# A change to a kernel

A Trainium2 kernel in Tile for eight cores. Each change is traced through the code before it is run; then its result is given, and at the end why.

## The inputs

From the reference program:

~~~python
kernel_name = 'mk_macaron_d1_jaxref_r8_ad4abf'
_drawn_inputs = setup_float32
def setup_float32(seed: int=0):
    np.random.seed(seed)
    _w = jnp.asarray
    def _L0_attn_setup():
        import jax, jax.numpy as jnp
        import numpy as np
        B, N, D = (4, 512, 128)
        EPS = 1e-05
        key = jax.random.key(0)
        kx, kq, kk, kv, ka, kg, ko = jax.random.split(key, 7)
        s = D ** (-0.5)
        return {'x': jax.random.normal(kx, (B, N, D), dtype=jnp.float32), 'gamma': jnp.ones((D,), dtype=jnp.float32), 'wq': jax.random.normal(kq, (D, D), dtype=jnp.float32) * s, 'wk': jax.random.normal(kk, (D, D), dtype=jnp.float32) * s, 'wv': jax.random.normal(kv, (D, D), dtype=jnp.float32) * s, 'wa': jax.random.normal(ka, (D, 2 * D), dtype=jnp.float32) * s, 'wg': jax.random.normal(kg, (D, D), dtype=jnp.float32) * s, 'wo': jax.random.normal(ko, (D, D), dtype=jnp.float32) * s}
    _L0_attn_in = _L0_attn_setup()
    def _L0_ffn_setup():
        import jax, jax.numpy as jnp
        import numpy as np
        B, S, D, E, H = (2, 128, 128, 16, 256)
        TOP_K = 2
        TEMP = 1.0
        key = jax.random.key(0)
        ks = jax.random.split(key, 4)
        sc_d = 1.0 / np.sqrt(D)
        sc_h = 1.0 / np.sqrt(H)
        return {'x': jax.random.normal(ks[0], (B, S, D), dtype=jnp.float32), 'Wr': jax.random.normal(ks[1], (D, E), dtype=jnp.float32) * sc_d, 'br': jnp.zeros((E,), dtype=jnp.float32), 'W1': jax.random.normal(ks[2], (E, D, H), dtype=jnp.float32) * sc_d, 'b1': jnp.zeros((E, H), dtype=jnp.float32), 'W2': jax.random.normal(ks[3], (E, H, D), dtype=jnp.float32) * sc_h, 'b2': jnp.zeros((E, D), dtype=jnp.float32)}
    _L0_ffn_in = _L0_ffn_setup()
    _d = {'L0_attn_x': _L0_attn_in['x'], 'L0_attn_gamma': _L0_attn_in['gamma'], 'L0_attn_wq': _L0_attn_in['wq'], 'L0_attn_wk': _L0_attn_in['wk'], 'L0_attn_wv': _L0_attn_in['wv'], 'L0_attn_wa': _L0_attn_in['wa'], 'L0_attn_wg': _L0_attn_in['wg'], 'L0_attn_wo': _L0_attn_in['wo'], 'L0_ffn_Wr': _L0_ffn_in['Wr'], 'L0_ffn_br': _L0_ffn_in['br'], 'L0_ffn_W1': _L0_ffn_in['W1'], 'L0_ffn_b1': _L0_ffn_in['b1'], 'L0_ffn_W2': _L0_ffn_in['W2'], 'L0_ffn_b2': _L0_ffn_in['b2']}
    _x0 = _d['L0_attn_x']
    _d['L0_attn_x'] = jax.random.normal(jax.random.fold_in(jax.random.key(0), 1), (32, 256, 128), dtype=_x0.dtype)
    del _x0
    return _d
def setup_float32(seed=0):
    import zlib
    import numpy as np
    out = dict(_drawn_inputs(seed))
    spreads = {'L0_attn_gamma': (1.0, 0.2),
     'L0_ffn_br': (0.0, 0.1),
     'L0_ffn_b1': (0.0, 0.1),
     'L0_ffn_b2': (0.0, 0.1)}
    factors = {}
    for name, (base, spread) in spreads.items():
        noise = np.random.default_rng([zlib.crc32(name.encode()), seed]).standard_normal(out[name].shape)
        drawn = base * np.exp(spread * noise) if base else spread * noise
        out[name] = jnp.asarray(drawn.astype(out[name].dtype))
    for name, factor in factors.items():
        out[name] = (out[name] * factor).astype(out[name].dtype)
    return out
def setup_inputs():
    return {k: jnp.asarray(v).astype(jnp.bfloat16) for k, v in setup_float32(0).items()}
~~~

## The kernel

This version passes the check below.

~~~python
import math
import concourse.bass as bass
import concourse.tile as tile
from concourse import mybir
from concourse.kernels.custom_comms.mesh import tile_mesh_allgather_device
F32 = mybir.dt.float32
BF = mybir.dt.bfloat16
U32 = mybir.dt.uint32
ACT = mybir.ActivationFunctionType
OP = mybir.AluOpType
ET = mybir.EngineType
D = 128
E = 16
NU = 4
T = 256
NT = T // 128
NP = E // 2
ALPHA = 0.25
MAGIC = 12582912.0
def input_shard_spec():
    return {"L0_attn_x": (("core_a", "core_b", "hbm"), None, None)}
def kernel(tc, ins, outs):
    nc = tc.nc
    x_in = ins["L0_attn_x"]
    out = outs[0]
    V, S, G, PE = nc.vector, nc.scalar, nc.gpsimd, nc.tensor
    from contextlib import ExitStack
    with ExitStack() as ctx:
        const = ctx.enter_context(tc.sbuf_pool(name="const", bufs=1))
        work = ctx.enter_context(tc.sbuf_pool(name="work", bufs=1))
        hpool = ctx.enter_context(tc.sbuf_pool(name="hpool", bufs=9))
        dram = ctx.enter_context(tc.tile_pool(name="dram", bufs=1, space=bass.MemoryType.DRAM))
        ph = ctx.enter_context(tc.psum_pool(name="ph", bufs=2))
        py = ctx.enter_context(tc.psum_pool(name="py", bufs=1))
        pm = ctx.enter_context(tc.psum_pool(name="pm", bufs=1))
        ctx.enter_context(tc.manual_schedule(engines={ET.Activation}))
        xtok = const.tile([128, NU, NT, D], BF, name="xtok")
        xflat = x_in[:, :, :].flatten().rearrange("(u p t d) -> p u t d", u=NU, p=128, t=NT)
        W1r = const.tile([128, E, 256], BF, name="W1r")
        W1 = const.tile([128, E, 256], BF, name="W1")
        W2 = const.tile([128, E * 2, D], BF, name="W2")
        w1v = ins["L0_ffn_W1"][:, :, :].rearrange("e d h -> d e h")
        w2v = ins["L0_ffn_W2"][:, :, :].rearrange("e (c h) o -> h (e c) o", c=2)
        wr_t = const.tile([128, E], BF, name="wr_t")
        br_t = const.tile([128, E], BF, name="br_t")
        b1_t = const.tile([1, E * 256], BF, name="b1_t")
        b2_t = const.tile([E, D], BF, name="b2_t")
        wa_raw = const.tile([128, 6, D], BF, name="wa_raw")
        wo_raw = const.tile([128, D], BF, name="wo_raw")
        gam = const.tile([128, 1], BF, name="gam")
        nc.sync.dma_start(out=xtok[:, 0], in_=xflat[:, 0])
        nc.scalar.dma_start(out=wr_t[:], in_=ins["L0_ffn_Wr"][:, :])
        nc.sync.dma_start(out=W1r[:, 0:4], in_=w1v[:, 0:4])
        nc.scalar.dma_start(out=b1_t[:], in_=ins["L0_ffn_b1"][:, :].rearrange("e h -> (e h)").unsqueeze(0))
        nc.scalar.dma_start(out=br_t[:], in_=ins["L0_ffn_br"][:].unsqueeze(0).to_broadcast([128, E]))
        nc.sync.dma_start(out=W1r[:, 4:10], in_=w1v[:, 4:10])
        nc.sync.dma_start(out=xtok[:, 1:4], in_=xflat[:, 1:4])
        nc.sync.dma_start(out=W1r[:, 10:16], in_=w1v[:, 10:16])
        nc.scalar.dma_start(out=b2_t[:], in_=ins["L0_ffn_b2"][:, :])
        nc.sync.dma_start(out=W2[:, 0:8], in_=w2v[:, 0:8])
        nc.sync.dma_start(out=W2[:, 8:20], in_=w2v[:, 8:20])
        nc.sync.dma_start(out=W2[:, 20:32], in_=w2v[:, 20:32])
        for i, nm in enumerate(("wq", "wk", "wv", "wg")):
            nc.sync.dma_start(out=wa_raw[:, i], in_=ins["L0_attn_" + nm][:, :])
        nc.sync.dma_start(out=wa_raw[:, 4:6], in_=ins["L0_attn_wa"][:, :].rearrange("d (c o) -> d c o", c=2))
        nc.sync.dma_start(out=wo_raw[:], in_=ins["L0_attn_wo"][:, :])
        nc.sync.dma_start(out=gam[:], in_=ins["L0_attn_gamma"][:].unsqueeze(1))
        S.preload_act_table_set("gelu_and_others")
        ident = const.tile([128, 128], BF, name="ident")
        onesb = const.tile([128, 128], BF, name="onesb")
        V.memset(onesb[:], 1.0)
        G.affine_select(out=ident[:], in_=onesb[:], compare_op=OP.is_equal, fill=0.0, base=0,
                        pattern=[[-1, 128]], channel_multiplier=1)
        idx_t = const.tile([128, E], F32, name="idx_t")
        G.iota(idx_t[:], pattern=[[1, E]], base=0, channel_multiplier=0, allow_small_or_imprecise_dtypes=True)
        o128 = const.tile([128, 1], BF, name="o128")
        V.memset(o128[:], 1.0 / 128)
        mhalf = const.tile([128, NT], F32, name="mhalf")
        V.memset(mhalf[:], -0.5)
        halfpi = const.tile([128, 1], F32, name="halfpi")
        V.memset(halfpi[:], math.pi / 2)
        inva = const.tile([1, 128], BF, name="inva")
        V.memset(inva[:], 1.0 / (128 * ALPHA))
        Cm = const.tile([128, 128], BF, name="Cm")
        V.tensor_scalar(out=Cm[:], in0=ident[:], scalar1=-1.0 / 128, scalar2=None, op0=OP.add)
        brp = const.tile([128, E], F32, name="brp")
        G.tensor_scalar(out=brp[:], in0=idx_t[:], scalar1=-2e-6, scalar2=None, op0=OP.mult)
        G.tensor_tensor(out=brp[:], in0=brp[:], in1=br_t[:], op=OP.add)
        wc32 = const.tile([128, E], F32, name="wc32")
        wchi = const.tile([128, E], BF, name="wchi")
        wclo = const.tile([128, E], BF, name="wclo")
        wa = const.tile([128, 6, D], BF, name="wa")
        wo = const.tile([128, D], BF, name="wo")
        gam32 = const.tile([128, 1], F32, name="gam32")
        scr = dram.tile([2, NU, E, T], BF, name="scr")
        free = ["pm0", "pm1", "pm2"]
        uid = [0]
        def acq():
            while not free:
                yield
            return free.pop(0)
        def ps(slot, shape, dt=F32):
            uid[0] += 1
            return pm.tile(shape, dt, name=f"{slot}_{uid[0]}", tag=slot)
        def wt(nm, u, dt=F32, shape=None):
            uid[0] += 1
            return work.tile(shape or [128, T], dt, name=f"{nm}_{u}_{uid[0]}", tag=f"{nm}{u}")
        def prep_attn():
            G.tensor_copy(out=gam32[:], in_=gam[:])
            G.tensor_scalar(out=wa[:], in0=wa_raw[:], scalar1=gam32[:], scalar2=None, op0=OP.mult)
            G.tensor_scalar(out=wo[:], in0=wo_raw[:], scalar1=0.5, scalar2=None, op0=OP.mult)
        def prep_router():
            s = free.pop(0)
            pwc = ps(s, [128, E])
            PE.matmul(pwc[:], lhsT=Cm[:], rhs=wr_t[:], start=True, stop=True)
            V.tensor_copy(out=wc32[:], in_=pwc[:])
            free.append(s)
            V.tensor_copy(out=wchi[:], in_=wc32[:])
            V.tensor_tensor(out=wclo[:], in0=wc32[:], in1=wchi[:], op=OP.subtract)
        def fold_w1(g):
            s = yield from acq()
            pw = ps(s, [128, 2, 256])
            pwf = pw[:].rearrange("p e h -> p (e h)")
            PE.matmul(pwf, lhsT=Cm[:], rhs=W1r[:, 2 * g:2 * g + 2].rearrange("p e h -> p (e h)"), start=True, stop=False)
            PE.matmul(pwf, lhsT=inva[:], rhs=b1_t[:, 512 * g:512 * g + 512], start=False, stop=True)
            yield
            if g % 2 == 0:
                S.copy(out=W1[:, 2 * g:2 * g + 2], in_=pw[:])
            else:
                V.tensor_copy(out=W1[:, 2 * g:2 * g + 2], in_=pw[:])
            free.append(s)
        def center(xb, u):
            s = yield from acq()
            pc = ps(s, [128, T])
            PE.matmul(pc[:], lhsT=Cm[:], rhs=xb, start=True, stop=True)
            yield
            xcb = wt("xcb", u, BF)
            S.copy(out=xcb[:], in_=pc[:])
            free.append(s)
            yield
            sq = wt("sq", u, BF)
            V.tensor_tensor(out=sq[:], in0=xcb[:], in1=xcb[:], op=OP.mult)
            yield
            return xcb, sq
        def spread(scale, xcb, u):
            dg = wt("dg", u, BF, [128, NT, 128])
            for t in range(NT):
                V.tensor_scalar(out=dg[:, t], in0=ident[:], scalar1=scale[:, t:t + 1], scalar2=None, op0=OP.mult)
            yield
            s = yield from acq()
            pb = ps(s, [128, T])
            PE.matmul(pb[:], lhsT=onesb[:], rhs=dg[:].rearrange("p t k -> p (t k)"), start=True, stop=True)
            yield
            xn = wt("xn", u, BF)
            V.tensor_tensor(out=xn[:], in0=xcb[:], in1=pb[:], op=OP.mult)
            free.append(s)
            return xn
        ready = {}
        def moe_pre(u, layer, xT, xhi):
            xcb, sq = yield from center(xhi, u)
            s = yield from acq()
            pst = ps(s, [128, NT, 32])
            for t in range(NT):
                cs = slice(128 * t, 128 * t + 128)
                if layer == 1:
                    PE.matmul(pst[:, t, :E], lhsT=xhi[:, cs], rhs=wchi[:], start=True, stop=False)
                    PE.matmul(pst[:, t, :E], lhsT=xhi[:, cs], rhs=wclo[:], start=False, stop=True)
                else:
                    PE.matmul(pst[:, t, :E], lhsT=xT[:, cs], rhs=wc32[:], start=True, stop=True)
                PE.matmul(pst[:, t, E:E + 1], lhsT=sq[:, cs], rhs=o128[:], start=True, stop=True)
            yield
            pss = wt("pss", u, F32, [128, NT, E + 1])
            V.tensor_copy(out=pss[:], in_=pst[:, :, :E + 1])
            free.append(s)
            ve = wt("ve", u, F32, [128, NT])
            V.tensor_scalar(out=ve[:], in0=pss[:, :, E], scalar1=1e-5, scalar2=None, op0=OP.add)
            yield
            rs = wt("rs", u, F32, [128, NT])
            G.tensor_tensor(out=rs[:], in0=ve[:], in1=mhalf[:], op=OP.pow)
            yield
            xn0 = yield from spread(rs, xcb, u)
            xn = wt("xs", u, BF)
            V.tensor_scalar(out=xn[:], in0=xn0[:], scalar1=ALPHA, scalar2=None, op0=OP.add)
            ready[(layer, u)] = xn
            yield
            bc = lambda a: a.unsqueeze(2).to_broadcast([128, NT, E])
            lg = wt("lg", u, F32, [128, NT, E])
            V.tensor_tensor(out=lg[:], in0=pss[:, :, :E], in1=bc(rs[:]), op=OP.mult)
            V.tensor_tensor(out=lg[:], in0=lg[:], in1=brp[:].unsqueeze(1).to_broadcast([128, NT, E]), op=OP.add)
            t8 = wt("t8", u, F32, [128, NT, 8])
            for t in range(NT):
                V.max(out=t8[:, t], in_=lg[:, t])
            yield
            dl = wt("dl", u, F32, [128, NT])
            V.tensor_tensor(out=dl[:], in0=t8[:, :, 0], in1=t8[:, :, 1], op=OP.subtract)
            c1 = wt("c1", u, F32, [128, NT, E])
            c2 = wt("c2", u, F32, [128, NT, E])
            V.tensor_tensor(out=c1[:], in0=lg[:], in1=bc(t8[:, :, 0]), op=OP.is_ge)
            V.tensor_tensor(out=c2[:], in0=lg[:], in1=bc(t8[:, :, 1]), op=OP.is_ge)
            yield
            th = wt("th", u, F32, [128, NT])
            S.activation(out=th[:], in_=dl[:], func=ACT.Tanh, scale=0.5)
            yield
            w2h = wt("w2h", u, F32, [128, NT])
            V.tensor_scalar(out=w2h[:], in0=th[:], scalar1=-0.5, scalar2=0.5, op0=OP.mult, op1=OP.add)
            V.tensor_tensor(out=c1[:], in0=c1[:], in1=bc(th[:]), op=OP.mult)
            V.tensor_tensor(out=c1[:], in0=c1[:], in1=bc(w2h[:]), op=OP.add)
            cb = wt("cb", u, BF, [128, NT, E])
            V.tensor_tensor(out=cb[:], in0=c1[:], in1=c2[:], op=OP.mult)
            yield
            s = yield from acq()
            pct = ps(s, [E, T], BF)
            for t in range(NT):
                PE.transpose(pct[:, 128 * t:128 * t + 128], cb[:, t], ident[:])
            yield
            cT = wt("cT", u, BF, [E, T])
            V.tensor_copy(out=cT[:], in_=pct[:])
            free.append(s)
            nc.sync.dma_start(out=scr[layer // 2, u], in_=cT[:])
            B = wt("B", u, BF, [128, E, T])
            for q in range(2):
                es = slice(8 * q, 8 * q + 8)
                nc.sync.dma_start(out=B[:, es], in_=scr[layer // 2, u, es].unsqueeze(0).to_broadcast([128, 8, T]))
            ready[(layer, u, "B")] = (cT, B)
        xTs = {}
        def pre1(u):
            s = yield from acq()
            pt = ps(s, [128, NT, 128], BF)
            for t in range(NT):
                PE.transpose(pt[:, t], xtok[:, u, t], ident[:])
            yield
            xT = wt("xT", u, BF)
            V.tensor_copy(out=xT[:].rearrange("d (p t) -> d t p", t=NT), in_=pt[:])
            free.append(s)
            xTs[u] = xT
            yield
            yield from moe_pre(u, 1, xT[:], xT[:])
        def chain(u, x1):
            xhi = wt("xh2", u, BF)
            V.tensor_copy(out=xhi[:], in_=x1[:])
            yield
            xcb, sq = yield from center(xhi[:], u)
            s = yield from acq()
            pst = ps(s, [128, NT])
            for t in range(NT):
                PE.matmul(pst[:, t:t + 1], lhsT=sq[:, 128 * t:128 * t + 128], rhs=o128[:], start=True, stop=True)
            yield
            ve = wt("ve", u, F32, [128, NT])
            V.tensor_scalar(out=ve[:], in0=pst[:], scalar1=1.0 + 1e-5 / 128, scalar2=1e-10 / 128, op0=OP.mult, op1=OP.add)
            free.append(s)
            yield
            sc = wt("rs", u, F32, [128, NT])
            G.tensor_tensor(out=sc[:], in0=ve[:], in1=mhalf[:], op=OP.pow)
            yield
            xr = yield from spread(sc, xcb, u)
            yield
            s = yield from acq()
            paa = ps(s, [128, 2, T])
            for i in range(2):
                PE.matmul(paa[:, i], lhsT=wa[:, 4 + i], rhs=xr[:], start=True, stop=True)
            yield
            aa = wt("aa", u, F32, [128, 2, T])
            S.copy(out=aa[:], in_=paa[:])
            free.append(s)
            s = yield from acq()
            pkv = ps(s, [128, 2, T])
            for i in range(2):
                PE.matmul(pkv[:, i], lhsT=wa[:, 1 + i], rhs=xr[:], start=True, stop=True)
            yield
            ar, ai = aa[:, 0], aa[:, 1]
            s2 = wt("s2", u, F32, [128, 2, T])
            G.tensor_tensor(out=s2[:], in0=aa[:], in1=aa[:], op=OP.mult)
            ks = wt("ks", u, BF)
            S.copy(out=ks[:], in_=pkv[:, 0])
            yield
            kv = wt("kv", u, BF)
            V.tensor_tensor(out=kv[:], in0=ks[:], in1=pkv[:, 1], op=OP.mult)
            free.append(s)
            s = yield from acq()
            pqg = ps(s, [128, 2, T])
            PE.matmul(pqg[:, 0], lhsT=wa[:, 0], rhs=xr[:], start=True, stop=True)
            PE.matmul(pqg[:, 1], lhsT=wa[:, 3], rhs=xr[:], start=True, stop=True)
            yield
            r2 = wt("r2", u)
            V.scalar_tensor_tensor(out=r2[:], in0=s2[:, 0], scalar=1e-30, in1=s2[:, 1], op0=OP.add, op1=OP.add)
            tg = wt("tg", u)
            S.activation(out=tg[:], in_=pqg[:, 1], func=ACT.Tanh, scale=0.5)
            yi = wt("yi", u)
            V.tensor_scalar(out=yi[:].bitcast(U32), in0=r2[:].bitcast(U32), scalar1=-0.5, scalar2=1597463007.0,
                            op0=OP.mult, op1=OP.add)
            yield
            qg = wt("qg", u, BF)
            V.scalar_tensor_tensor(out=qg[:], in0=tg[:], scalar=1.0, in1=pqg[:, 1], op0=OP.add, op1=OP.mult)
            V.tensor_tensor(out=qg[:], in0=qg[:], in1=pqg[:, 0], op=OP.mult)
            free.append(s)
            na = wt("na", u)
            for it in range(2):
                G.tensor_tensor(out=na[:], in0=yi[:], in1=yi[:], op=OP.mult)
                G.tensor_tensor(out=na[:], in0=na[:], in1=r2[:], op=OP.mult)
                yield
                G.tensor_scalar(out=na[:], in0=na[:], scalar1=-0.5, scalar2=1.5, op0=OP.mult, op1=OP.add)
                yield
                G.tensor_tensor(out=yi[:], in0=yi[:], in1=na[:], op=OP.mult)
                yield
            r = wt("r", u)
            G.tensor_tensor(out=r[:], in0=yi[:], in1=r2[:], op=OP.mult)
            yield
            yield
            den = wt("tg", u)
            V.scalar_tensor_tensor(out=den[:].bitcast(U32), in0=ar.bitcast(U32), scalar=0x80000000,
                                   in1=r[:].bitcast(U32), op0=OP.bitwise_and, op1=OP.bitwise_or)
            V.tensor_tensor(out=den[:], in0=den[:], in1=ar, op=OP.add)
            tm = wt("tm", u)
            S.activation(out=tm[:], in_=r[:], func=ACT.Tanh, scale=0.5)
            yield
            S.preload_act_table_set("trig_and_small")
            rec = wt("rec", u)
            V.reciprocal(out=rec[:], in_=den[:])
            V.tensor_tensor(out=rec[:], in0=rec[:], in1=ai, op=OP.mult)
            m = wt("m", u)
            G.tensor_scalar(out=m[:], in0=den[:], scalar1=0.0, scalar2=math.pi / 2, op0=OP.is_lt, op1=OP.mult)
            mag = tm
            G.tensor_scalar(out=mag[:], in0=tm[:], scalar1=0.5, scalar2=0.5, op0=OP.mult, op1=OP.add)
            at = wt("r", u)
            S.activation(out=at[:], in_=rec[:], func=ACT.Arctan)
            ph_ = wt("yi", u)
            V.tensor_tensor_scan(out=ph_[:], data0=at[:], data1=m[:], initial=0.0, op0=OP.add, op1=OP.add)
            f = wt("na", u)
            V.tensor_scalar(out=f[:], in0=ph_[:], scalar1=1.0 / math.pi, scalar2=MAGIC, op0=OP.mult, op1=OP.add)
            V.tensor_scalar(out=f[:], in0=f[:], scalar1=MAGIC, scalar2=-math.pi, op0=OP.subtract, op1=OP.mult)
            V.tensor_tensor(out=f[:], in0=f[:], in1=ph_[:], op=OP.add)
            af = wt("r2", u)
            V.tensor_scalar(out=af[:].bitcast(U32), in0=f[:].bitcast(U32), scalar1=0x7FFFFFFF, scalar2=None, op0=OP.bitwise_and)
            sn, cn = wt("sn", u, BF), wt("cn", u, BF)
            S.activation(out=sn[:], in_=f[:], func=ACT.Sin, scale=1.9999)
            S.activation(out=cn[:], in_=af[:], func=ACT.Sin, scale=-1.9999, bias=halfpi[:])
            S.preload_act_table_set("gelu_and_others")
            yield
            wre, wim = wt("wre", u, BF), wt("wim", u, BF)
            V.tensor_tensor(out=wim[:], in0=kv[:], in1=sn[:], op=OP.mult)
            V.tensor_tensor(out=wre[:], in0=kv[:], in1=cn[:], op=OP.mult)
            zr, zi = wt("zr", u, BF), wt("zi", u, BF)
            V.tensor_tensor_scan(out=zi[:], data0=mag[:], data1=wim[:], initial=0.0, op0=OP.mult, op1=OP.add)
            V.tensor_tensor_scan(out=zr[:], data0=mag[:], data1=wre[:], initial=0.0, op0=OP.mult, op1=OP.add)
            yield
            V.tensor_tensor(out=zi[:], in0=zi[:], in1=sn[:], op=OP.mult)
            V.tensor_tensor(out=zr[:], in0=zr[:], in1=cn[:], op=OP.mult)
            V.tensor_tensor(out=zr[:], in0=zr[:], in1=zi[:], op=OP.add)
            V.tensor_tensor(out=zr[:], in0=zr[:], in1=qg[:], op=OP.mult)
            yield
            s = yield from acq()
            po = ps(s, [128, T])
            PE.matmul(po[:], lhsT=wo[:], rhs=zr[:], start=True, stop=True)
            yield
            x2 = wt("x2", u)
            V.tensor_tensor(out=x2[:], in0=x1[:], in1=po[:], op=OP.add)
            free.append(s)
            xh3 = wt("xh3", u, BF)
            V.tensor_copy(out=xh3[:], in_=x2[:])
            x2s[u] = x2
            yield
            yield from moe_pre(u, 3, x2[:], xh3[:])
        x2s = {}
        def post3(u, y):
            x3 = wt("x3", u, BF)
            V.scalar_tensor_tensor(out=x3[:], in0=y[:], scalar=0.5, in1=x2s[u][:], op0=OP.mult, op1=OP.add)
            s = yield from acq()
            pt = ps(s, [128, NT, 128], BF)
            xv = x3[:].rearrange("d (p t) -> d t p", t=NT)
            for t in range(NT):
                PE.transpose(pt[:, t], xv[:, t], ident[:])
            if u < NU - 1:
                yield
            mine = wt("mine", u, BF, [128, NT * D])
            S.copy(out=mine[:], in_=pt[:].rearrange("p t d -> p (t d)"))
            free.append(s)
            every = const.tile([128, 8, NT * D], BF, name=f"every{u}", tag=f"every{u % 2}")
            tile_mesh_allgather_device(tc, every[:], mine[:], "R p f -> S p R f", replica_groups=[list(range(8))])
            ov = out[:, :, :].flatten().rearrange("(r u p f) -> u p r f", r=8, u=NU, p=128)
            nc.sync.dma_start(out=ov[u], in_=every[:])
        side = []
        def tick():
            for g in list(side):
                try:
                    next(g)
                except StopIteration:
                    side.remove(g)
        pairs = [(l, u, q) for l in (1, 3) for u in range(NU) for q in range(NP)]
        ht, hst, yt = {}, {}, {}
        def do_w1(k):
            l, u, q = pairs[k]
            while (l, u) not in ready:
                tick()
            xn = ready[(l, u)]
            hp = ph.tile([128, 2, 2, T], F32, name=f"hp{k}", tag="hp")
            for j in range(2):
                for c in range(2):
                    PE.matmul(hp[:, j, c], lhsT=W1[:, 2 * q + j, 128 * c:128 * c + 128], rhs=xn[:], start=True, stop=True)
            h = hpool.tile([128, 2, 2, T], BF, name=f"h{k}", tag="h")
            S.activation(out=h[:], in_=hp[:], func=ACT.Gelu)
            ht[k] = h
        def do_hs(k):
            l, u, q = pairs[k]
            while (l, u, "B") not in ready:
                tick()
            cT, B = ready[(l, u, "B")]
            hs = hpool.tile([128, 2, 2, T], BF, name=f"hs{k}", tag="hs", bufs=4)
            V.tensor_tensor(out=hs[:], in0=ht.pop(k)[:], in1=B[:, 2 * q:2 * q + 2].unsqueeze(2).to_broadcast([128, 2, 2, T]), op=OP.mult)
            hst[k] = hs
        def do_w2(k):
            l, u, q = pairs[k]
            cT, B = ready[(l, u, "B")]
            xn = ready[(l, u)]
            hs = hst.pop(k)
            if q == 0:
                yt[(l, u)] = py.tile([128, T], F32, name=f"y{l}{u}", tag="py")
                PE.matmul(yt[(l, u)][:], lhsT=Cm[:], rhs=xn[:], start=True, stop=False)
                PE.matmul(yt[(l, u)][:], lhsT=b2_t[:], rhs=cT[:], start=False, stop=False)
            y = yt[(l, u)]
            for j in range(2):
                for c in range(2):
                    PE.matmul(y[:], lhsT=W2[:, 4 * q + 2 * j + c], rhs=hs[:, j, c], start=False,
                              stop=(q == NP - 1 and j == 1 and c == 1))
            if q == NP - 1:
                if l == 1:
                    x1 = wt("x1", u)
                    V.scalar_tensor_tensor(out=x1[:], in0=y[:], scalar=0.5, in1=xTs[u][:], op0=OP.mult, op1=OP.add)
                    side.append(chain(u, x1))
                else:
                    side.append(post3(u, y))
        def folds():
            for g in range(NP):
                yield from fold_w1(g)
        side.append(pre1(0))
        tick()
        prep_router()
        tick()
        tick()
        tick()
        tick()
        side.append(folds())
        for i in range(4):
            tick()
        side.append(pre1(1))
        while (1, 0) not in ready:
            tick()
        prep_attn()
        nh = nw = 0
        N = len(pairs)
        for k in range(N + 12):
            if k < N:
                do_w1(k)
                tick()
            if k == 2:
                side.append(pre1(2))
            if k == 6:
                side.append(pre1(3))
            lag = max(1, 6 - max(0, k - 6)) if k < N else 0
            n = 0
            while nh < N and nh <= min(k - lag, N - 1) and n < 2:
                do_hs(nh)
                nh += 1
                n += 1
            while nw < min(nh - (1 if nh < N else 0), N):
                do_w2(nw)
                nw += 1
            tick()
        while side:
            tick()
~~~

## The check

Each version is built for the chip and then run in the instruction-level simulator with its race detector on. The run must end, and the outputs must be finite and agree with the reference within bounds. A version can fail by a data race, a semaphore race, a deadlock, NaN or inf, wrong values, a read of memory that it has not written, or a refusal by the build. The simulator fills memory that was never written with NaN and refuses most reads of bytes that still belong to an earlier tile. Tile gives a tile its slot at its first write; tiles of one tag take their slots in the order in which the code first writes them, while other ready work may be reordered; a deadlock over slots is found when the kernel is built. The race detector takes semaphore waits and drains, with what follows from them, as order. Queue order serves between TensorE's matmuls and transposes, except in the row-tile case below; on another engine it does not order a compute instruction's write after an earlier compute instruction's read, whatever the distance. It also counts as data races, when nothing orders them, two engines on one PSUM bank and 32-partition quadrant, reads included; two matmuls from different row tiles of one tiling mode into one bank and quadrant; and two Pool instructions in which different Q7 cores both read or both write the same 16 partitions, the cores being counted from each operand's start partition. A wait on an engine's compute instruction covers its earlier compute instructions. Most reads of SBUF or PSUM bytes last written under another tensor's name are refused, padding included.

## Change 1, to the kernel above

~~~diff
--- before.py
+++ after.py
@@ -295,12 +295,10 @@
             free.append(s)
             na = wt("na", u)
             for it in range(2):
-                G.tensor_tensor(out=na[:], in0=yi[:], in1=yi[:], op=OP.mult)
+                G.scalar_tensor_tensor(out=na[:], in0=yi[:], scalar=-0.5, in1=yi[:], op0=OP.mult, op1=OP.mult)
                 G.tensor_tensor(out=na[:], in0=na[:], in1=r2[:], op=OP.mult)
                 yield
-                G.tensor_scalar(out=na[:], in0=na[:], scalar1=-0.5, scalar2=1.5, op0=OP.mult, op1=OP.add)
-                yield
-                G.tensor_tensor(out=yi[:], in0=yi[:], in1=na[:], op=OP.mult)
+                G.scalar_tensor_tensor(out=yi[:], in0=na[:], scalar=1.5, in1=yi[:], op0=OP.add, op1=OP.mult)
                 yield
             r = wt("r", u)
             G.tensor_tensor(out=r[:], in0=yi[:], in1=r2[:], op=OP.mult)
@@ -313,14 +311,15 @@
             tm = wt("tm", u)
             S.activation(out=tm[:], in_=r[:], func=ACT.Tanh, scale=0.5)
             yield
-            S.preload_act_table_set("trig_and_small")
             rec = wt("rec", u)
             V.reciprocal(out=rec[:], in_=den[:])
             V.tensor_tensor(out=rec[:], in0=rec[:], in1=ai, op=OP.mult)
             m = wt("m", u)
-            G.tensor_scalar(out=m[:], in0=den[:], scalar1=0.0, scalar2=math.pi / 2, op0=OP.is_lt, op1=OP.mult)
+            V.tensor_scalar(out=m[:], in0=den[:], scalar1=0.0, scalar2=math.pi / 2, op0=OP.is_lt, op1=OP.mult)
             mag = tm
             G.tensor_scalar(out=mag[:], in0=tm[:], scalar1=0.5, scalar2=0.5, op0=OP.mult, op1=OP.add)
+            yield
+            S.preload_act_table_set("trig_and_small")
             at = wt("r", u)
             S.activation(out=at[:], in_=rec[:], func=ACT.Arctan)
             ph_ = wt("yi", u)
~~~

### Trace

1. Hunks in order. (a) In `chain`'s Newton loop the first Pool square becomes `G.scalar_tensor_tensor` with -0.5 folded in. (b) The Pool `tensor_scalar` and the final multiply become one `G.scalar_tensor_tensor`, dropping one `yield` per trip; tags `na{u}`, `yi{u}`, `r2{u}`. (c) `preload_act_table_set("trig_and_small")` moves below `mag`, with a new `yield` before it. (d) `m` moves from Pool to Vector; tag `m{u}`. No PSUM bank, shape or hand-written semaphore changes.

2. Arithmetic of the loop. Old: `na = yi*yi`, `na *= r2`, `na = -0.5*na + 1.5`, `yi *= na`. New: `na = (yi*-0.5)*yi`, `na = na*r2`, `yi = (na+1.5)*yi`. Both give yi(1.5 - 0.5·r2·yi²). Scaling by -0.5 is exact away from underflow, so rounding is nearly unchanged. Extreme: r2 = 1e-30 gives yi near 1e15 and yi² near 1e30, finite in fp32. Values agree over trips 0 and 1.

3. Is `na` written before its first read? On trip 0 the first instruction writes all of `na` [128, 256] fp32 and reads only `yi`, which `V.tensor_scalar(out=yi[:].bitcast(U32)...` wrote earlier under that tile. `r2` was written by `V.scalar_tensor_tensor(out=r2[:]...`. The last instruction writes `yi` in place over `in1=yi[:]`, element for element, in fp32. Trip 1 overwrites `na`, whose earlier reader is the preceding Pool instruction. Bytes and names are sound.

4. Do consecutive Pool instructions race across Q7 cores? Each operand starts at partition 0 and spans 128 partitions, so core k touches 16k..16k+15 in every one. The producer and reader of any partition are the same core, and Tile tracks the RAW and WAR edges on these tiles as well. Nothing different cores share.

5. Are the new Pool operands legal? All are SBUF fp32 tiles from `work`; none is PSUM, which Pool cannot reach. The immediates are -0.5 and 1.5 with mult and add. Two tensor inputs are what `G.tensor_tensor` already takes, one scalar what `G.tensor_scalar` takes. The open question is whether the combined form exists on Pool: every earlier `scalar_tensor_tensor` here is on `V`. The Trainium skill does not say that Pool accepts or refuses it. This stays the uncertain point.

6. `m` on Vector: `in0=den[:]` is fp32 SBUF, ops `is_lt` then `mult` with immediates, a plain two-op `tensor_scalar`. `den` was written by Vector, its reader `V.reciprocal` is also Vector, and the consumer `V.tensor_tensor_scan(... data1=m[:]` is Vector too. Tile emits the same-engine RAW wait. It removes a Pool-to-Vector crossing; the full tile is still written before the scan.

7. Activation table order. Activation is under `manual_schedule`, so its instructions keep code order. Can another generator put a Gelu or Tanh between the trig preload and `S.preload_act_table_set("gelu_and_others")`? The new `yield` stands before the trig preload. From there through Arctan, both Sin calls and the gelu preload no yield occurs, so no other generator runs. During the new yield other work sees the gelu set, which `tm`'s Tanh already used. The set is right at each call.

8. Slots across the new yield. `at = wt("r", u)` reuses `r`'s slot; readers of `r` are `den`'s first Vector instruction and `tm`, both earlier in code. `ph_` reuses `yi`, last read by the Pool multiply into `r`. `f` reuses `na`, last read in trip 1. `af` reuses `r2`, last read into `r`. Each predecessor's last access precedes its successor's first write, and tags carry u, so units do not mix.

9. Tick counts: the loop yields fall from 6 to 4 and one is added, so `chain` is one tick shorter. Can this upset the `free` list or waits? No `pm` slot is held there: `free.append(s)` follows `qg`, and the next `acq` is for `po`. `do_w1` and `do_hs` tick until their `ready` key appears, so they depend on progress, not on a count. In-order Activation: Arctan waits on `rec`, which needs only Vector and Pool work on earlier data, none behind a later Gelu. `h` has 9 slots with at most about seven awaiting `hs`, set by `lag`. No cycle appears.

10. Weighing. Data, ordering, table sets and slots close. The riskiest new access is Pool's in-place `G.scalar_tensor_tensor(out=yi[:]...`, closed on ordering by the same-core partition split and Tile's edges. The remaining risk is a build refusal of that form on Pool, which no printed line establishes. The forecast is a pass, with that refusal as the alternative.

Verdict before the run: it passes the check (chance of passing: 62 in 100).

### Result

The version was refused by the build.

~~~text
ValueError: I-753: Engine Pool is invalid for TensorScalarPtr instruction. Must be DVE. A scalar_tensor_tensor runs only on the Vector engine (DVE), and the compiler refuses the program. Use nc.vector.scalar_tensor_tensor
~~~

## Trying a fix

Step 5 left exactly this open: whether the combined form exists on Pool. The message settles it: `scalar_tensor_tensor` becomes TensorScalarPtr, invalid on Pool. Both new `G.scalar_tensor_tensor` lines in the Newton loop, into `na` and `yi`, need Vector; every other printed one is already on `V`.

~~~diff
--- before.py
+++ after.py
@@ -296,8 +296,8 @@
             na = wt("na", u)
             for it in range(2):
-                G.scalar_tensor_tensor(out=na[:], in0=yi[:], scalar=-0.5, in1=yi[:], op0=OP.mult, op1=OP.mult)
+                V.scalar_tensor_tensor(out=na[:], in0=yi[:], scalar=-0.5, in1=yi[:], op0=OP.mult, op1=OP.mult)
                 G.tensor_tensor(out=na[:], in0=na[:], in1=r2[:], op=OP.mult)
                 yield
-                G.scalar_tensor_tensor(out=yi[:], in0=na[:], scalar=1.5, in1=yi[:], op0=OP.add, op1=OP.mult)
+                V.scalar_tensor_tensor(out=yi[:], in0=na[:], scalar=1.5, in1=yi[:], op0=OP.add, op1=OP.mult)
                 yield
             r = wt("r", u)
~~~

Both fused forms now run on Vector, where the kernel already uses fp32 `scalar_tensor_tensor`, so the refusal should go. The product with `r2` stays on Pool, so `na` and `yi` cross engines in each trip; Tile tracks those reads and writes and adds the waits. Tags, tile sizes and yields are unchanged, and the arithmetic is that of step 2. What remains is a second fault hidden by the refusal, in the moved preload or the new order of instructions, which looks unlikely. Chance of passing: 88 in 100.

The patched version passed the check.

The pass confirms that the engine was the fault and that the hidden faults which the forecast weighed do not show. It does not prove each moved hunk, since none was tested alone, and the patched version was not run on a chip. The patch cures the fault for the check and keeps both fusions. It gives up keeping the whole Newton loop on Pool: `na` now crosses engines in each trip. The forecast named `yi` as well, and that was wrong: in the loop only Vector reads and writes `yi`, and Pool first reads it after the loop, in the product into `r`. No other printed line needs mending.

## Why change 1 failed

A `scalar_tensor_tensor` is built for the Vector engine alone; the rule comes from the build's own text. Operand shapes, dtypes and order play no part, since the form itself is refused on Pool. Before the change the loop was protected because its Pool work was split into `G.tensor_tensor` and `G.tensor_scalar`, each of which the build accepts there.

On a chip. The build refuses this version, so no program exists and nothing reaches a chip.

The trace in hindsight. Step 5 asked the deciding question, "whether the combined form exists on Pool", and noted that every earlier `scalar_tensor_tensor` is on `V`. It left the question open, and the forecast of step 10, a pass, is what proved wrong. That `G.tensor_tensor` and `G.tensor_scalar` are legal on Pool does not make their combination legal there.

The printed code gave a hint rather than proof: the passing kernel's `r2`, `den`, `qg`, `x1` and `x3` all use `V.scalar_tensor_tensor`, while its Pool work in this loop is split.

The arithmetic of step 2, the table order of step 7 and the yield count of step 9 hold. The patched version keeps all three: the fused arithmetic, the moved preload and the same yields.

To carry over. When a change fuses Pool `tensor_tensor` and `tensor_scalar` instructions into a `scalar_tensor_tensor`, check that the fused instruction exists on that engine: the build accepts it only on Vector.
